# Two chained GroupNorm attention blocks, four heads then one, over images

A Trainium2 kernel in raw Bass, and a series of changes to it. Each change is traced through the code, then its result is given.

Each body `i` has an x phase, which scores block 0 of image `i` over four heads and eight key tiles, and a y phase, which from body 1 on scores block 1 of image `i - 1`. GroupNorm, projections, row maxima and softmax sums run as background steps spread between those scores, and they share the two PSUM banks of `work`. The tensor, vector and sync engines walk the same step lists: the tensor engine raises `work_full` once per work step, and the vector engine raises `work_free` when it has evacuated the bank. The scalar engine writes exponentials into `sum0`, `sum1` and a ring of ten `probs` slots, GPSIMD and the vector engine add them up, and the tensor engine accumulates the value products in `acc`. `qs` and `ks` have two copies by image parity, and their first 96 partitions are filled by the `stack` DMAs, while `sum1` shares its bytes with `part[0]`.

## The inputs

The reference program's inputs, by name, type and shape:

~~~text
x: float32 [16, 128, 32, 32]
L0_conv_gn_scale: float32 [128]
L0_conv_gn_bias: float32 [128]
L0_conv_Wq: float32 [128, 128]
L0_conv_bq: float32 [128]
L0_conv_Wk: float32 [128, 128]
L0_conv_bk: float32 [128]
L0_conv_Wv: float32 [128, 128]
L0_conv_bv: float32 [128]
L0_conv_Wp: float32 [128, 128]
L0_conv_bp: float32 [128]
L1_conv_gn_w: float32 [128]
L1_conv_gn_b: float32 [128]
L1_conv_qkv_w: float32 [384, 128]
L1_conv_qkv_b: float32 [384]
L1_conv_proj_w: float32 [128, 128]
L1_conv_proj_b: float32 [128]
~~~

## The kernel

This version passes the check below.

~~~python
from contextlib import ExitStack
import math
import concourse.bass as bass
from concourse import mybir
F32 = mybir.dt.float32
F32R = mybir.dt.float32r
ALU = mybir.AluOpType
ACT = mybir.ActivationFunctionType
AX = mybir.AxisListType
C = 128
N = 1024
HALF = 512
KT = N // C
HEADS = 4
DH = C // HEADS
SPLIT = 3 * DH
SHIFT = 2
NVEC = 12
P_RING = 10
SCALE = 1.0 / math.sqrt(C)
EPS = (1e-6, 1e-5)
WQ, WK, WV, WP = range(4)
GAMMA, BETA, BQ, BK, BV, BP = range(6)
MAXES_IN_X = 20
def background_x(i, images):
    own, nxt, last = i - 1, i + 1, i - 2
    has_own = not isinstance(i, int) or 0 <= own < images
    has_last = not isinstance(i, int) or 0 <= last < images
    has_next = not isinstance(i, int) or nxt < images
    steps = []
    if has_next:
        steps += [("stats0", nxt, 0)]
    if has_last:
        steps += [("sums1", last, 0), ("sums1", last, 1)]
    if has_own:
        steps += [("q1", own, 0), ("q1", own, 1), ("k1", own, 0), ("k1", own, 1)]
    if has_next:
        steps += [("mean0", nxt, 0)]
    if has_own:
        steps += [("v1", own, 0), ("v1", own, 1)]
    if has_next:
        steps += [("var0", nxt, 0)]
    if has_own:
        steps += [("max1", own, n) for n in range(4)]
    if has_next:
        steps += [("norm0", nxt, 0), ("q0", nxt, 0), ("q0", nxt, 1), ("k0", nxt, 0), ("k0", nxt, 1)]
    if has_last:
        steps += [("recip1", last, 0)]
    if has_own:
        steps += [("max1", own, n) for n in range(4, 8)]
    if has_next:
        steps += [("v0", nxt, 0), ("v0", nxt, 1)]
    if has_own:
        steps += [("max1", own, n) for n in range(8, 16)]
    if has_last:
        steps += [("scale1", last, 0)]
    if has_own:
        steps += [("gather1", own, 0), ("shift1", own, 0)]
    if has_last:
        steps += [("proj1", last, 0), ("proj1", last, 1)]
    if has_next:
        steps += [("max0", nxt, n) for n in range(MAXES_IN_X)]
    return steps
def background_y(i, images):
    nxt = i + 1
    has_this = not isinstance(i, int) or i < images
    has_next = not isinstance(i, int) or nxt < images
    count = MAXES_IN_X
    steps = []
    def maxes(n):
        nonlocal count
        found = [("max0", nxt, count + m) for m in range(n)] if has_next else []
        count += n
        return found
    total = 2 * KT * HEADS
    steps += maxes(6)
    if has_this:
        steps += [("sums0", i, 0), ("sums0", i, 1)]
    steps += maxes(12)
    if has_this:
        steps += [("recip0", i, 0)]
    steps += maxes(6)
    if has_this:
        steps += [("scale0", i, 0)]
    steps += maxes(1)
    if has_this:
        steps += [("proj0", i, 0), ("proj0", i, 1), ("stats1", i, 0)]
    steps += maxes(2)
    if has_this:
        steps += [("mean1", i, 0)]
    steps += maxes(2)
    if has_this:
        steps += [("var1", i, 0)]
    steps += maxes(3)
    if has_this:
        steps += [("norm1", i, 0)]
    steps += maxes(total - count)
    if has_next:
        steps += [("gather0", nxt, 0), ("shift0", nxt, 0)]
    return steps
def background_start():
    return ([("stats0", 0, 0), ("mean0", 0, 0), ("var0", 0, 0), ("norm0", 0, 0),
             ("q0", 0, 0), ("q0", 0, 1), ("k0", 0, 0), ("k0", 0, 1), ("v0", 0, 0), ("v0", 0, 1)]
            + [("max0", 0, n) for n in range(2 * KT * HEADS)] + [("gather0", 0, 0), ("shift0", 0, 0)])
WORK = ("sums", "q", "k", "v", "mean", "var", "max", "shift", "proj")
def uses_work(step):
    return step[0][:-1] in WORK
def work_count(steps):
    return sum(map(uses_work, steps))
def bass_two_attention_blocks(nc, x, weights, vectors, constants, out):
    images = x.shape[0]
    x_dram = x.rearrange("b c h w -> b c (h w)")
    out_dram = out.rearrange("b c h w -> b c (h w)")
    per_body = work_count(background_x(5, images)) + work_count(background_y(5, images))
    def work_before_x(i):
        if isinstance(i, int) and i < 2:
            at = work_count(background_start())
            for n in range(i):
                at += work_count(background_x(n, images)) + work_count(background_y(n, images))
            return at
        if isinstance(i, int) and i >= images:
            at = work_before_x(images - 1)
            for n in range(images - 1, i):
                at += work_count(background_x(n, images)) + work_count(background_y(n, images))
            return at
        return work_before_x(1) + work_count(background_x(1, images)) \
            + work_count(background_y(1, images)) + (i - 2) * per_body
    def work_before_y(i, xs):
        return work_before_x(i) + work_count(xs)
    def before_x(i, x_count, y_count):
        return 0 if isinstance(i, int) and i == 0 else (x_count + y_count) * i - y_count
    def before_y(i, x_count, y_count):
        if isinstance(i, int) and i >= images:
            return before_x(i, x_count, y_count)
        return before_x(i, x_count, y_count) + x_count
    def scores_before(i, y):
        return (before_y if y else before_x)(i, KT * HEADS, KT)
    def ring_before(i, y):
        return (before_y if y else before_x)(i, (KT - 1) * HEADS, KT - 1)
    def pv_before(i, y):
        return (before_y if y else before_x)(i, KT, KT)
    POOL_HEADS = HEADS - 1
    def pool_adds_before(i, y):
        return (before_y if y else before_x)(i, (KT - 1) * POOL_HEADS, KT - 1)
    def saved_before(i, y):
        return (before_y if y else before_x)(i, 1, 1)
    def ring_slot(i, parity, y, n):
        j = i if isinstance(i, int) else 2 + parity
        return (ring_before(j, y) + n) % P_RING
    with ExitStack() as ctx:
        def sb(name, shape, dt=F32):
            return ctx.enter_context(nc.sbuf_tensor(name, shape, dt))
        def ps(name, shape, dt=F32):
            return ctx.enter_context(nc.psum_tensor(name, shape, dt))
        def sem(name):
            return ctx.enter_context(nc.semaphore(name))
        wts = sb("wts", [C, 8, C])
        vecs = sb("vecs", [C, NVEC])
        consts = sb("consts", [C, 3, C])
        ones = sb("ones", [C, C], F32R)
        minus_half = sb("minus_half", [C, 1])
        xin = sb("xin", [C, 2, N])
        x1 = sb("x1", [C, 2, N])
        xh = sb("xh", [C, N])
        part = [sb(n, [C, N], F32R) for n in ("q_hi", "q_lo", "k_hi", "k_lo")]
        qs = [sb(f"q_stack{p}", [C, HEADS, N], F32R) for p in range(2)]
        ks = [sb(f"k_stack{p}", [C, HEADS, N], F32R) for p in range(2)]
        part1 = [sb(n, [C, N], F32R) for n in ("q1_hi", "q1_lo", "k1_hi", "k1_lo")]
        shift1 = sb("shift1", [C, N], F32R)
        v0 = sb("v0", [C, 2, KT, C])
        v1 = sb("v1", [C, KT, C])
        probs = sb("probs", [C, P_RING, N])
        sum0 = sb("sum0", [C, HEADS, N])
        sum1 = part[0][:, :].bitcast(F32)
        mix = sb("mix", [C, N])
        rb = sb("rb", [C, N])
        compact = [sb(f"compact{b}", [C, h * KT]) for b, h in ((0, HEADS), (1, 1))]
        halfmax = [sb(f"halfmax{b}", [C, h * KT, 2]) for b, h in ((0, HEADS), (1, 1))]
        rowmax = [sb(f"rowmax{b}", [C, h * KT]) for b, h in ((0, HEADS), (1, 1))]
        neg = [sb(n, [HEADS * KT, C], F32R) for n in ("neg_hi", "neg_lo")]
        stats = [sb(f"stats{b}", [C, 2, 6]) for b in range(2)]
        mv = [sb(f"mv{b}", [C, 2]) for b in range(2)]
        gn = [sb(f"gn{b}", [C, 8]) for b in range(2)]
        proj_bias = sb("proj_bias", [C, 2])
        DIFF, GMEAN, VARIN, VAREPS, RSTD, GAIN, MG, OFFSET = range(8)
        sums_dram = [nc.dram_tensor(f"sums_dram{b}", (h, N), F32).ap() for b, h in ((0, HEADS), (1, 1))]
        recip_dram = [nc.dram_tensor(f"recip_dram{b}", (h, N), F32).ap() for b, h in ((0, HEADS), (1, 1))]
        score = [ps(f"score{n}", [C, N]) for n in range(2)]
        acc = ps("acc", [C, N])
        work = [ps(f"work{n}", [C, HALF]) for n in range(2)]
        const_loaded = sem("const_loaded")
        pool_ready = sem("pool_ready")
        bias_ready = sem("bias_ready")
        x_loaded = sem("x_loaded")
        work_full = sem("work_full")
        work_free = sem("work_free")
        hi_done = [sem(f"hi_done{b}") for b in range(2)]
        neg_done = [sem(f"neg_done{b}") for b in range(2)]
        dve_setup = sem("dve_setup")
        gn_chain = [sem(f"gn_chain{b}") for b in range(2)]
        GN_CHAIN = 10
        rstd_done = [sem(f"rstd_done{b}") for b in range(2)]
        stacked = sem("stacked")
        STACK_DMAS = 6 * HEADS
        rowmax_done = [sem(f"rowmax_done{b}") for b in range(2)]
        shift_loaded = [sem(f"shift_loaded{b}") for b in range(2)]
        score_full = sem("score_full")
        probs_done = sem("probs_done")
        pv_done = sem("pv_done")
        pool_added = sem("pool_added")
        dve_added = sem("dve_added")
        saved = sem("saved")
        sums_out = [sem(f"sums_out{b}") for b in range(2)]
        sums_in = [sem(f"sums_in{b}") for b in range(2)]
        recip_done = [sem(f"recip_done{b}") for b in range(2)]
        recip_out = [sem(f"recip_out{b}") for b in range(2)]
        rb_loaded = [sem(f"rb_loaded{b}") for b in range(2)]
        scaled = [sem(f"scaled{b}") for b in range(2)]
        x1_done = sem("x1_done")
        stored = sem("stored")
        def w(b, which):
            return wts[:, 4 * b + which, :]
        def vec(b, which):
            return vecs[:, 6 * b + which:6 * b + which + 1]
        identity = consts[:, 0, :]
        def halves(h):
            return slice(HALF * h, HALF * (h + 1))
        def tile(t):
            return slice(C * t, C * (t + 1))
        def head(h):
            return slice(DH * h, DH * (h + 1))
        def position(steps, base, name, arg):
            n = 0
            for s in steps:
                if s[0] == name and s[2] == arg:
                    return base + n
                n += uses_work(s)
            return None
        def x_position(i, name, arg):
            return position(background_x(i, images), work_before_x(i), name, arg)
        def y_position(i, name, arg):
            return position(background_y(i, images), work_before_y(i, background_x(i, images)), name, arg)
        def work_parity(i, parity, y):
            j = i if isinstance(i, int) else 2 + parity
            return (work_before_y(j, background_x(j, images)) if y else work_before_x(j)) % 2
        def spread(steps, gaps):
            cut = [len(steps) * g // gaps for g in range(gaps + 1)]
            return [steps[a:b] for a, b in zip(cut, cut[1:])]
        def gaps_x(i):
            return spread(background_x(i, images), KT * HEADS)
        Y_FILLED = 14
        def gaps_y(i):
            return spread(background_y(i, images), Y_FILLED) + [[]] * (2 * KT - Y_FILLED)
        def parity_of(s, parity):
            name, b = s[0][:-1], int(s[0][-1])
            same = name in ("sums", "recip", "scale", "proj") or (b == 1 and name in ("stats", "mean", "var", "norm"))
            return parity if same else 1 - parity
        def bodies(engine, body):
            body(0, 0)
            body(1, 1)
            with engine.Fori(1, images // 2 - 1) as pair:
                body(2 * pair, 0)
                body(2 * pair + 1, 1)
            body(images - 2, 0)
            body(images - 1, 1)
        block = ctx.enter_context(nc.Block())
        @block.sync
        def _(sp):
            sp.dma_start(xin[:, 0, :], x_dram[0]).then_inc(x_loaded, 16)
            sp.dma_start(wts[:, :, :], weights).then_inc(const_loaded, 16)
            sp.dma_start(vecs[:, :], vectors).then_inc(const_loaded, 16)
            sp.dma_start(consts[:, :, :], constants).then_inc(const_loaded, 16)
            sp.dma_start(xin[:, 1, :], x_dram[1]).then_inc(x_loaded, 16)
            def stack(img, par, which, evacuated):
                sp.wait_ge(work_free, evacuated + 1)
                hi, lo = part[2 * which], part[2 * which + 1]
                dst = (qs, ks)[which][par]
                for group, src in enumerate((hi, lo, hi) if which == 0 else (hi, hi, lo)):
                    for h in range(HEADS):
                        sp.dma_start(dst[DH * group:DH * (group + 1), h, :].bitcast(F32),
                                     src[head(h), :].bitcast(F32)).then_inc(stacked, 16)
            def step(s, par, at):
                name, img, arg = s
                b = int(name[-1])
                name = name[:-1]
                if name == "q" and b == 0 and arg == 1:
                    stack(img, par, 0, at)
                elif name == "k" and b == 0 and arg == 1:
                    stack(img, par, 1, at)
                elif name == "shift":
                    sp.wait_ge(work_free, at + 1)
                    if b == 0:
                        dst = qs[par]
                        rows = [dst[SPLIT + n:SPLIT + n + 1, :, :].rearrange("p h (t n) -> p (h t) n", t=KT)
                                for n in range(SHIFT)]
                    else:
                        if not (isinstance(img, int) and img == 0):
                            sp.wait_ge(score_full, scores_before(img, True) + KT)
                        rows = [shift1[n:n + 1, :].rearrange("p (t n) -> p t n", t=KT) for n in range(SHIFT)]
                    for dst, src in zip(rows, neg):
                        sp.dma_start(dst.bitcast(F32), src[0:(HEADS if b == 0 else 1) * KT, :].bitcast(F32)).then_inc(shift_loaded[b], 16)
                elif name == "sums" and arg == 1:
                    sp.wait_ge(work_free, at + 1)
                    heads = HEADS if b == 0 else 1
                    for h in range(heads):
                        sp.dma_start(sums_dram[b][h:h + 1, :], rb[DH * h:DH * h + 1, :]).then_inc(sums_out[b], 16)
                    sp.wait_ge(sums_out[b], 16 * heads * (img + 1))
                    sp.dma_start(compact[b][:, :].rearrange("p (h e) -> p h e", h=heads),
                                 sums_dram[b].rearrange("h (p e) -> p h e", p=C)).then_inc(sums_in[b], 16)
                elif name == "recip":
                    heads = HEADS if b == 0 else 1
                    sp.wait_ge(recip_done[b], img + 1)
                    sp.dma_start(recip_dram[b].rearrange("h (p e) -> p h e", p=C),
                                 compact[b][:, :].rearrange("p (h e) -> p h e", h=heads)).then_inc(recip_out[b], 16)
                    sp.wait_ge(recip_out[b], 16 * (img + 1))
                    rows = C // heads
                    for h in range(heads):
                        sp.dma_start(rb[rows * h:rows * (h + 1), :],
                                     recip_dram[b][h:h + 1, :].to_broadcast([rows, N])).then_inc(rb_loaded[b], 16)
                elif name == "proj" and arg == 1:
                    sp.wait_ge(work_free, at + 1)
                    if b == 1:
                        sp.dma_start(out_dram[img], x1[:, par, :]).then_inc(stored, 16)
                    elif not (isinstance(img, int) and img + 2 >= images):
                        sp.dma_start(xin[:, par, :], x_dram[img + 2]).then_inc(x_loaded, 16)
            def run(steps, base, parity):
                n = base
                for s in steps:
                    step(s, parity_of(s, parity), n)
                    n = n + uses_work(s)
            run(background_start(), 0, 1)
            def body(i, parity):
                xs = background_x(i, images)
                run(xs, work_before_x(i), parity)
                run(background_y(i, images), work_before_y(i, xs), parity)
            bodies(sp, body)
            run(background_x(images, images), work_before_x(images), 0)
            run(background_x(images + 1, images), work_before_x(images + 1), 1)
            sp.wait_ge(stored, 16 * images)
        @block.gpsimd
        def _(pool):
            fills = [(ones[:, :].bitcast(F32), 1.0), (minus_half[:, :], -0.5), (shift1[:, :].bitcast(F32), 0.0)]
            fills += [(ks[p][SPLIT:C, :, :].bitcast(F32), 1.0) for p in range(2)]
            for n, (dst, value) in enumerate(fills):
                if n:
                    pool.wait_ge(pool_ready, n)
                pool.memset(dst, value).then_inc(pool_ready, 1)
            def rstd(b, img):
                pool.wait_ge(gn_chain[b], GN_CHAIN * img + 6)
                pool.tensor_tensor(gn[b][:, RSTD:RSTD + 1], gn[b][:, VAREPS:VAREPS + 1], minus_half[:, :],
                                   ALU.pow).then_inc(rstd_done[b], 1)
            def add(i, parity, y, kt, h):
                pool.wait_ge(probs_done, scores_before(i, y) + (kt if y else HEADS * kt + h) + 1)
                n = kt - 1 if y else HEADS * (kt - 1) + h
                total = sum1[:, :] if y else sum0[:, h, :]
                if kt == 1:
                    pool.wait_ge(pv_done, pv_before(i, y) + 1)
                else:
                    pool.wait_ge(pool_added, pool_adds_before(i, y) + (kt - 2 if y else POOL_HEADS * (kt - 2) + h) + 1)
                pool.tensor_tensor(total, total, probs[:, ring_slot(i, parity, y, n), :],
                                   ALU.add).then_inc(pool_added, 1)
            pool.wait_ge(pool_ready, 5)
            rstd(0, 0)
            RSTD_AT = 3
            def body(i, parity):
                if not (isinstance(i, int) and i + 1 >= images):
                    rstd(0, i + 1)
                for kt in range(1, KT):
                    for h in range(POOL_HEADS):
                        add(i, parity, False, kt, h)
                if not (isinstance(i, int) and i == 0):
                    for kt in range(1, KT):
                        add(i, parity, True, kt, 0)
                        if kt == RSTD_AT:
                            rstd(1, i)
                else:
                    rstd(1, i)
            bodies(pool, body)
            for kt in range(1, KT):
                add(images, 0, True, kt, 0)
        @block.scalar
        def _(act):
            def exp(i, parity, y, kt, h):
                n = kt if y else HEADS * kt + h
                act.wait_ge(score_full, scores_before(i, y) + n + 1)
                if kt == 0:
                    dst = sum1[:, :] if y else sum0[:, h, :]
                    if y and not (isinstance(i, int) and i == 1):
                        act.wait_ge(work_full, x_position(i, "sums1", 1) + 1)
                    if y:
                        act.wait_ge(stacked, 16 * STACK_DMAS * (images if isinstance(i, int) and i + 2 > images else i + 2))
                    if not y and h == 0 and not (isinstance(i, int) and i == 0):
                        act.wait_ge(work_full, y_position(i - 1, "sums0", 1) + 1)
                else:
                    r = n - 1 if y else n - HEADS
                    free_probs(i, y, r)
                    dst = probs[:, ring_slot(i, parity, y, r), :]
                act.activation(dst, score[n % 2][:, :], ACT.Exp, scale=SCALE).then_inc(probs_done, 1)
            def free_probs(i, y, r):
                u = r - P_RING
                per_x = (KT - 1) * HEADS
                if y and u < 0 and not (isinstance(i, int) and i >= images):
                    y, u = False, u + per_x
                elif u < 0:
                    if isinstance(i, int) and i <= 1:
                        if i == 0:
                            return
                        i, y, u = 0, False, u + per_x
                    else:
                        i, y, u = i - 1, True, u + KT - 1
                        if u < 0:
                            y, u = False, u + per_x
                if y:
                    act.wait_ge(pv_done, pv_before(i, True) + u + 2)
                    act.wait_ge(pool_added, pool_adds_before(i, True) + u + 1)
                    return
                kt, h = u // HEADS + 1, u % HEADS
                act.wait_ge(pv_done, pv_before(i, False) + kt + 1)
                if h < POOL_HEADS:
                    act.wait_ge(pool_added, pool_adds_before(i, False) + POOL_HEADS * (kt - 1) + h + 1)
                else:
                    act.wait_ge(dve_added, (KT - 1) * i + kt)
            def save(i, y):
                act.wait_ge(pv_done, pv_before(i, y) + KT)
                if y:
                    if not (isinstance(i, int) and i >= images):
                        act.wait_ge(work_full, y_position(i, "proj0", 1) + 1)
                    else:
                        act.wait_ge(work_full, x_position(i, "proj1", 1) + 1)
                elif not (isinstance(i, int) and i < 2):
                    act.wait_ge(work_full, x_position(i, "proj1", 1) + 1)
                act.copy(mix[:, :], acc[:, :]).then_inc(saved, 1)
            def body(i, parity):
                for kt in range(KT):
                    for h in range(HEADS):
                        exp(i, parity, False, kt, h)
                    if kt == 0 and not (isinstance(i, int) and i < 2):
                        save(i - 1, True)
                if isinstance(i, int) and i == 0:
                    save(0, False)
                    return
                for kt in range(KT):
                    exp(i, parity, True, kt, 0)
                    if kt == 0:
                        save(i, False)
            bodies(act, body)
            save(images - 1, True)
            for kt in range(KT):
                exp(images, 0, True, kt, 0)
            save(images, True)
        @block.vector
        def _(dve):
            def step(s, par, at, bank):
                name, img, arg = s
                b = int(name[-1])
                name = name[:-1]
                chain = gn_chain[b]
                g = gn[b]
                first = isinstance(img, int) and img == 0
                def col(n):
                    return g[:, n:n + 1]
                def full():
                    dve.wait_ge(work_full, at + 1)
                if name == "stats":
                    src = xin[:, par, :] if b == 0 else x1[:, par, :]
                    if b == 0:
                        dve.wait_ge(x_loaded, 16 * (img + 1))
                    else:
                        dve.wait_ge(x1_done, 2 * (img + 1))
                    for h in range(2):
                        dve.bn_stats(stats[b][:, h, :], src[:, halves(h)]).then_inc(chain, 1)
                    dve.wait_ge(chain, GN_CHAIN * img + 2)
                    dve.tensor_copy(col(GAIN), stats[b][:, 0, 0:1])
                    dve.bn_aggr(mv[b][:, :], stats[b][:, :, :]).then_inc(chain, 1)
                elif name == "mean":
                    full()
                    dve.tensor_tensor(col(DIFF), mv[b][:, 0:1], work[bank][:, 0:1], ALU.subtract).then_inc(chain, 1)
                    dve.tensor_copy(col(GMEAN), work[bank][:, 0:1]).then_inc(work_free, 1)
                    dve.wait_ge(chain, GN_CHAIN * img + 4)
                    dve.scalar_tensor_tensor(out=col(VARIN), in0=col(DIFF), scalar=col(DIFF), in1=mv[b][:, 1:2],
                                             op0=ALU.mult, op1=ALU.add).then_inc(chain, 1)
                elif name == "var":
                    full()
                    dve.tensor_scalar(col(VAREPS), work[bank][:, 0:1], EPS[b], None, ALU.add).then_inc(chain, 1)
                    dve.wait_ge(chain, GN_CHAIN * img + 6)
                    dve.tensor_copy(col(MG), work[bank][:, 0:1]).then_inc(work_free, 1)
                elif name == "norm":
                    dve.wait_ge(rstd_done[b], img + 1)
                    dve.tensor_tensor(col(GAIN), col(RSTD), vec(b, GAMMA), ALU.mult).then_inc(chain, 1)
                    dve.wait_ge(chain, GN_CHAIN * img + 7)
                    dve.tensor_tensor(col(MG), col(GMEAN), col(GAIN), ALU.mult).then_inc(chain, 1)
                    dve.wait_ge(chain, GN_CHAIN * img + 8)
                    dve.tensor_tensor(col(OFFSET), vec(b, BETA), col(MG), ALU.subtract).then_inc(chain, 1)
                    dve.wait_ge(chain, GN_CHAIN * img + 9)
                    src = xin[:, par, :] if b == 0 else x1[:, par, :]
                    dve.tensor_scalar(xh[:, :], src, col(GAIN), col(OFFSET), ALU.mult, ALU.add).then_inc(chain, 1)
                elif name in ("q", "k"):
                    full()
                    which = 0 if name == "q" else 1
                    if b == 0:
                        hi, lo = part[2 * which], part[2 * which + 1]
                        if arg == 0 and not first:
                            dve.wait_ge(stacked, 16 * STACK_DMAS * img)
                        if name == "q" and arg == 0 and not (isinstance(img, int) and img < 2):
                            dve.wait_ge(score_full, scores_before(img - 2, False) + KT * HEADS)
                    else:
                        hi, lo = part1[2 * which], part1[2 * which + 1]
                        if name == "q" and arg == 0 and not first:
                            dve.wait_ge(score_full, scores_before(img, True) + KT)
                    bias = vec(b, BQ if which == 0 else BK)
                    dve.tensor_scalar(hi[:, halves(arg)], work[bank][:, :], bias, None, ALU.add).then_inc(hi_done[b], 1)
                    dve.wait_ge(hi_done[b], 4 * img + 2 * which + arg + 1)
                    dve.scalar_tensor_tensor(out=lo[:, halves(arg)], in0=work[bank][:, :], scalar=bias,
                                             in1=hi[:, halves(arg)].bitcast(F32), op0=ALU.add,
                                             op1=ALU.subtract).then_inc(work_free, 1)
                elif name == "v":
                    full()
                    if b == 0 and arg == 0 and not (isinstance(img, int) and img < 2):
                        dve.wait_ge(pv_done, pv_before(img - 2, False) + KT)
                    if b == 1 and arg == 0 and not first:
                        dve.wait_ge(pv_done, pv_before(img, True) + KT)
                    dst = v0[:, par, :, :] if b == 0 else v1[:, :, :]
                    dve.tensor_copy(dst[:, 4 * arg:4 * arg + 4, :].rearrange("p t n -> p (t n)"),
                                    work[bank][:, :]).then_inc(work_free, 1)
                elif name == "max":
                    full()
                    dve.tensor_reduce(halfmax[b][:, arg // 2, arg % 2:arg % 2 + 1], work[bank][:, :], AX.X,
                                      ALU.max).then_inc(work_free, 1)
                elif name == "gather":
                    dve.wait_ge(work_free, at)
                    dve.tensor_reduce(rowmax[b][:, :], halfmax[b][:, :, :], AX.X, ALU.max).then_inc(rowmax_done[b], 1)
                elif name == "shift":
                    full()
                    rows = (HEADS if b == 0 else 1) * KT
                    src = work[bank][0:rows, 0:C]
                    neg_hi, neg_lo = (n[0:rows, :] for n in neg)
                    if b == 1:
                        dve.wait_ge(shift_loaded[0], 32 * (images if isinstance(img, int) and img + 2 > images else img + 2))
                    elif not (isinstance(img, int) and img < 2):
                        dve.wait_ge(shift_loaded[1], 32 * (img - 1))
                    elif not first:
                        dve.wait_ge(shift_loaded[0], 32 * img)
                    dve.tensor_scalar(neg_hi, src, -1.0, None, ALU.mult).then_inc(neg_done[b], 1)
                    dve.wait_ge(neg_done[b], img + 1)
                    dve.scalar_tensor_tensor(out=neg_lo, in0=src, scalar=-1.0, in1=neg_hi.bitcast(F32),
                                             op0=ALU.mult, op1=ALU.subtract).then_inc(work_free, 1)
                elif name == "sums":
                    full()
                    dve.tensor_copy(rb[:, halves(arg)], work[bank][:, :]).then_inc(work_free, 1)
                elif name == "recip":
                    dve.wait_ge(sums_in[b], 16 * (img + 1))
                    dve.reciprocal(compact[b][:, :], compact[b][:, :]).then_inc(recip_done[b], 1)
                elif name == "scale":
                    dve.wait_ge(rb_loaded[b], 16 * (HEADS if b == 0 else 1) * (img + 1))
                    dve.wait_ge(saved, saved_before(img, False) + 1 if b == 0 else saved_before(img + 1, True) + 1)
                    dve.tensor_tensor(mix[:, :], mix[:, :], rb[:, :], ALU.mult).then_inc(scaled[b], 1)
                elif name == "proj":
                    full()
                    dst = x1[:, par, halves(arg)]
                    if b == 0 and arg == 0 and not (isinstance(img, int) and img < 2):
                        dve.wait_ge(stored, 16 * (img - 1))
                    res = xin[:, par, halves(arg)] if b == 0 else dst
                    dve.scalar_tensor_tensor(out=dst, in0=work[bank][:, :], scalar=proj_bias[:, b:b + 1], in1=res,
                                             op0=ALU.add, op1=ALU.add).then_inc(work_free, 1)
                    if b == 0:
                        dve.wait_ge(work_free, at + 1)
                        dve.tensor_scalar(dst, dst, math.sqrt(0.5), None, ALU.mult).then_inc(x1_done, 1)
            def add(i, parity, kt):
                h = HEADS - 1
                dve.wait_ge(probs_done, scores_before(i, False) + HEADS * kt + h + 1)
                if kt == 1:
                    dve.wait_ge(pv_done, pv_before(i, False) + 1)
                else:
                    dve.wait_ge(dve_added, (KT - 1) * i + kt - 1)
                dve.tensor_tensor(sum0[:, h, :], sum0[:, h, :], probs[:, ring_slot(i, parity, False, HEADS * (kt - 1) + h), :],
                                  ALU.add).then_inc(dve_added, 1)
            dve.wait_ge(const_loaded, 48)
            for b in range(2):
                dve.wait_ge(bias_ready, b + 1)
                dve.tensor_tensor(proj_bias[:, b:b + 1], acc[:, HALF * b:HALF * b + 1], vec(b, BP),
                                  ALU.add).then_inc(dve_setup, 1)
            dve.wait_ge(dve_setup, 2)
            def run(steps, at, bank, parity):
                for s in steps:
                    step(s, parity_of(s, parity), at, bank)
                    if uses_work(s):
                        at, bank = at + 1, 1 - bank
                return at, bank
            run(background_start(), 0, 0, 1)
            def body(i, parity):
                at, bank = work_before_x(i), work_parity(i, parity, False)
                for g, steps in enumerate(gaps_x(i)):
                    at, bank = run(steps, at, bank, parity)
                    if g % HEADS == HEADS - 1 and g // HEADS >= 2:
                        add(i, parity, g // HEADS - 1)
                for g, steps in enumerate(gaps_y(i)):
                    at, bank = run(steps, at, bank, parity)
                    if g == 0:
                        add(i, parity, KT - 1)
            bodies(dve, body)
            run(background_x(images, images), work_before_x(images), work_parity(images, 0, False), 0)
            run(background_x(images + 1, images), work_before_x(images + 1), work_parity(images + 1, 1, False), 1)
        @block.tensor
        def _(pe):
            def step(s, par, at, bank):
                name, img, arg = s
                b = int(name[-1])
                name = name[:-1]
                out_bank = work[bank]
                if not uses_work(s):
                    return
                if not (isinstance(at, int) and at < 2):
                    pe.wait_ge(work_free, at - 1)
                if name == "mean":
                    pe.wait_ge(gn_chain[b], GN_CHAIN * img + 3)
                    mm = pe.matmul(out_bank[:, 0:1], consts[:, 1 + b, :], mv[b][:, 0:1], start=True, stop=True)
                elif name == "var":
                    pe.wait_ge(gn_chain[b], GN_CHAIN * img + 5)
                    mm = pe.matmul(out_bank[:, 0:1], consts[:, 1 + b, :], gn[b][:, VARIN:VARIN + 1], start=True, stop=True)
                elif name in ("q", "k"):
                    pe.wait_ge(gn_chain[b], GN_CHAIN * img + 10)
                    mm = pe.matmul(out_bank[:, :], w(b, WQ if name == "q" else WK), xh[:, halves(arg)], start=True, stop=True)
                elif name == "v":
                    for t in range(4):
                        mm = pe.matmul(out_bank[:, tile(t)], xh[:, tile(4 * arg + t)], w(b, WV), start=True, stop=True)
                elif name == "max":
                    t, half = arg // 2, arg % 2
                    if b == 0:
                        h, t = t // KT, t % KT
                        if arg == 0:
                            pe.wait_ge(stacked, 16 * STACK_DMAS * (img + 1))
                        mm = pe.matmul(out_bank[:, :], qs[par][0:SPLIT, h, tile(t)], ks[par][0:SPLIT, h, halves(half)],
                                       start=True, stop=True)
                    else:
                        if arg == 0:
                            pe.wait_ge(hi_done[1], 4 * (img + 1))
                        mm = pe.matmul(out_bank[:, :], part1[0][:, tile(t)], part1[2][:, halves(half)], start=True, stop=True)
                elif name == "shift":
                    pe.wait_ge(rowmax_done[b], img + 1)
                    rows = (HEADS if b == 0 else 1) * KT
                    mm = pe.transpose(out_bank[0:rows, 0:C], rowmax[b][:, :], identity)
                elif name == "sums":
                    if b == 0:
                        pe.wait_ge(pool_added, pool_adds_before(img, False) + (KT - 1) * POOL_HEADS)
                        pe.wait_ge(dve_added, (KT - 1) * (img + 1))
                        for h in range(HEADS):
                            mm = pe.matmul(out_bank[head(h), :], ones[:, 0:DH].bitcast(F32), sum0[:, h, halves(arg)], start=True,
                                           stop=True, tile_position=(0, DH * h))
                    else:
                        pe.wait_ge(pool_added, pool_adds_before(img + 1, True) + KT - 1)
                        mm = pe.matmul(out_bank[:, :], ones[:, :].bitcast(F32), sum1[:, halves(arg)], start=True, stop=True)
                elif name == "proj":
                    pe.wait_ge(scaled[b], img + 1)
                    mm = pe.matmul(out_bank[:, :], w(b, WP), mix[:, halves(arg)], start=True, stop=True)
                mm.then_inc(work_full, 1)
            def scores0(i, parity, kt, h):
                n = HEADS * kt + h
                if kt == 0 and h == 0:
                    pe.wait_ge(shift_loaded[0], 32 * (i + 1))
                if not (isinstance(i, int) and i == 0 and n < 2):
                    pe.wait_ge(probs_done, scores_before(i, False) + n - 1)
                for half in range(2):
                    mm = pe.matmul(score[n % 2][:, halves(half)], ks[parity][0:SPLIT + SHIFT, h, tile(kt)],
                                   qs[parity][0:SPLIT + SHIFT, h, halves(half)], start=True, stop=True)
                mm.then_inc(score_full, 1)
            def scores1(i, kt):
                if kt == 0:
                    pe.wait_ge(shift_loaded[1], 32 * i)
                pe.wait_ge(probs_done, scores_before(i, True) + kt - 1)
                q_hi, q_lo, k_hi, k_lo = part1
                for half in range(2):
                    dst = score[kt % 2][:, halves(half)]
                    pe.matmul(dst, k_hi[:, tile(kt)], q_hi[:, halves(half)], start=True, stop=False)
                    pe.matmul(dst, k_hi[:, tile(kt)], q_lo[:, halves(half)], start=False, stop=False)
                    pe.matmul(dst, k_lo[:, tile(kt)], q_hi[:, halves(half)], start=False, stop=False)
                    mm = pe.matmul(dst, ones[:, :], shift1[:, halves(half)], start=False, stop=True)
                mm.then_inc(score_full, 1)
            def pv(i, parity, y, kt, half):
                if half == 0:
                    pe.wait_ge(probs_done, scores_before(i, y) + (kt + 1 if y else HEADS * (kt + 1)))
                    if kt == 0 and not (isinstance(i, int) and i == 0):
                        pe.wait_ge(saved, saved_before(i, y))
                for h in range(1 if y else HEADS):
                    if y:
                        dst, v = acc[:, halves(half)], v1[:, kt, :]
                        src = sum1[:, halves(half)] if kt == 0 else probs[:, ring_slot(i, parity, True, kt - 1), halves(half)]
                        where = None
                    else:
                        dst, v = acc[head(h), halves(half)], v0[:, parity, kt, head(h)]
                        src = sum0[:, h, halves(half)] if kt == 0 else \
                            probs[:, ring_slot(i, parity, False, HEADS * (kt - 1) + h), halves(half)]
                        where = (0, DH * h)
                    mm = pe.matmul(dst, v, src, start=kt == 0, stop=kt == KT - 1, tile_position=where)
                if half == 1:
                    mm.then_inc(pv_done, 1)
            pe.wait_ge(const_loaded, 48)
            for b in range(2):
                pe.matmul(acc[:, HALF * b:HALF * b + 1], w(b, WP), vec(b, BV), start=True, stop=True).then_inc(bias_ready, 1)
            pe.wait_ge(dve_setup, 2)
            pe.wait_ge(pool_ready, 5)
            def run(steps, at, bank, parity):
                for s in steps:
                    step(s, parity_of(s, parity), at, bank)
                    if uses_work(s):
                        at, bank = at + 1, 1 - bank
                return at, bank
            run(background_start(), 0, 0, 1)
            def body(i, parity):
                at, bank = work_before_x(i), work_parity(i, parity, False)
                gaps = gaps_x(i)
                for kt in range(KT):
                    if kt > 0:
                        before = (i, parity, False, kt - 1)
                    elif isinstance(i, int) and i < 2:
                        before = (0, 0, False, KT - 1) if i == 1 else None
                    else:
                        before = (i - 1, 1 - parity, True, KT - 1)
                    if isinstance(i, int) and i == 1 and kt == 0:
                        before = None
                    for h in range(HEADS):
                        scores0(i, parity, kt, h)
                        at, bank = run(gaps[HEADS * kt + h], at, bank, parity)
                        if h % 2 and before:
                            pv(*before, h // 2)
                gaps = gaps_y(i)
                if isinstance(i, int) and i == 0:
                    for half in range(2):
                        pv(i, parity, False, KT - 1, half)
                    for steps in gaps:
                        at, bank = run(steps, at, bank, parity)
                    return
                for kt in range(KT):
                    scores1(i, kt)
                    before = (i, parity, True, kt - 1) if kt else (i, parity, False, KT - 1)
                    for half in range(2):
                        at, bank = run(gaps[2 * kt + half], at, bank, parity)
                        pv(*before, half)
            bodies(pe, body)
            for half in range(2):
                pv(images - 1, 1, True, KT - 1, half)
            run(background_x(images, images), work_before_x(images), work_parity(images, 0, False), 0)
            for kt in range(KT):
                scores1(images, kt)
                if kt:
                    for half in range(2):
                        pv(images, 0, True, kt - 1, half)
            for half in range(2):
                pv(images, 0, True, KT - 1, half)
            run(background_x(images + 1, images), work_before_x(images + 1), work_parity(images + 1, 1, False), 1)
def kernel(**inputs):
    import numpy as np
    import concourse.bacc as bacc
    from concourse.bass_utils import run_bass_kernel_spmd as run
    a = {k: np.ascontiguousarray(v) for k, v in inputs.items()}
    wq1, wk1, wv1 = a["L1_conv_qkv_w"].reshape(3, C, C)
    weights = np.ascontiguousarray(np.stack(
        [a["L0_conv_Wq"], a["L0_conv_Wk"], a["L0_conv_Wv"], a["L0_conv_Wp"],
         wq1.T, wk1.T, wv1.T, a["L1_conv_proj_w"].T], axis=1))
    bq1, bk1, bv1 = a["L1_conv_qkv_b"].reshape(3, C)
    vectors = np.ascontiguousarray(np.stack(
        [a["L0_conv_gn_scale"], a["L0_conv_gn_bias"], a["L0_conv_bq"], a["L0_conv_bk"], a["L0_conv_bv"],
         a["L0_conv_bp"], a["L1_conv_gn_w"], a["L1_conv_gn_b"], bq1, bk1, bv1, a["L1_conv_proj_b"]], axis=1))
    channel = np.arange(C)
    constants = np.stack(
        [np.eye(C)] + [(channel[:, None] // g == channel[None, :] // g) / g for g in (C // 32, C // 8)],
        axis=1).astype(np.float32)
    arrays = {"x_dram": a["x"], "weights_dram": weights, "vectors_dram": vectors,
              "constants_dram": np.ascontiguousarray(constants)}
    nc = bacc.Bacc("TRN2", target_bir_lowering=False, num_devices=1)
    args = [nc.dram_tensor(n, v.shape, mybir.dt.from_np(v.dtype), kind="ExternalInput").ap() for n, v in arrays.items()]
    out = nc.dram_tensor("out_0_dram", a["x"].shape, F32, kind="ExternalOutput").ap()
    bass_two_attention_blocks(nc, *args, out)
    return run(nc, [arrays], core_ids=[0]).results[0]["out_0_dram"]
~~~

## The check

Each version is built for the chip and then run in the instruction-level simulator with its race detector on. The run must end, and the outputs must be finite and agree with the reference within bounds. A version can fail by a data race (a PSUM bank conflict among them), a semaphore race, a deadlock, NaN or inf, wrong values, a read of memory that it has not written, or a refusal by the build. The simulator fills memory that was never written with NaN and refuses most reads of bytes that still belong to an earlier tile.

## Change 1, to the kernel above

~~~diff
--- before.py
+++ after.py
@@ -284,6 +284,8 @@
                 b = int(name[-1])
                 name = name[:-1]
                 if name == "q" and b == 0 and arg == 1:
+                    if not (isinstance(img, int) and img < 2):
+                        sp.wait_ge(score_full, scores_before(img - 2, False) + KT * HEADS)
                     stack(img, par, 0, at)
                 elif name == "k" and b == 0 and arg == 1:
                     stack(img, par, 1, at)
@@ -319,6 +321,7 @@
                                      recip_dram[b][h:h + 1, :].to_broadcast([rows, N])).then_inc(rb_loaded[b], 16)
                 elif name == "proj" and arg == 1:
                     sp.wait_ge(work_free, at + 1)
+                    sp.wait_ge(const_loaded, 48)
                     if b == 1:
                         sp.dma_start(out_dram[img], x1[:, par, :]).then_inc(stored, 16)
                     elif not (isinstance(img, int) and img + 2 >= images):
@@ -470,7 +473,7 @@
                     for h in range(2):
                         dve.bn_stats(stats[b][:, h, :], src[:, halves(h)]).then_inc(chain, 1)
                     dve.wait_ge(chain, GN_CHAIN * img + 2)
-                    dve.tensor_copy(col(GAIN), stats[b][:, 0, 0:1])
+                    dve.wait_ge(const_loaded, 48)
                     dve.bn_aggr(mv[b][:, :], stats[b][:, :, :]).then_inc(chain, 1)
                 elif name == "mean":
                     full()
@@ -501,8 +504,6 @@
                         hi, lo = part[2 * which], part[2 * which + 1]
                         if arg == 0 and not first:
                             dve.wait_ge(stacked, 16 * STACK_DMAS * img)
-                        if name == "q" and arg == 0 and not (isinstance(img, int) and img < 2):
-                            dve.wait_ge(score_full, scores_before(img - 2, False) + KT * HEADS)
                     else:
                         hi, lo = part1[2 * which], part1[2 * which + 1]
                         if name == "q" and arg == 0 and not first:
~~~

The wait on `score_full` moves from the vector engine's `q` step to the sync engine's `q` step before `stack`, a `const_loaded` wait joins the sync `proj` step, and another replaces the copy into `col(GAIN)` in `stats`. Two things are to be checked: whether `qs` and `ks` are overwritten only after `scores0` of two images earlier has read them, and whether `bn_aggr` reads `stats[b]` only after both `bn_stats` finish.

For `img` of 2 or more, `q0` stands in the body of `img - 1`. `qs[par]` and `ks[par]` were last read by the 32 `scores0` calls of `img - 2`, two matmuls each, and the second carries `mm.then_inc(score_full, 1)`. The awaited `scores_before(img - 2, False) + KT * HEADS`, which is 0 + 32 for image 2, therefore needs the last of those calls. The sync engine waits for it before the 12 DMAs into `qs` and issues the 12 into `ks` later in its stream, so both follow the reads. The vector step itself writes `part`, whose `stack` reads stay covered by `dve.wait_ge(stacked, 16 * STACK_DMAS * img)`.

Each `bn_stats` carries `.then_inc(chain, 1)`, and each image adds 10. At `dve.wait_ge(chain, GN_CHAIN * img + 2)` the vector engine has issued exactly 10·img + 2 increments, so the wait needs both `bn_stats`, and `bn_aggr` reads finished data. The added `const_loaded` waits ask for 48, which the three loads of 16 supply. `norm` still writes `col(GAIN)` before reading it.

Verdict: it passes the check.

Result: the version passed the check.

## Change 2, to the kernel above

~~~diff
--- before.py
+++ after.py
@@ -501,8 +501,6 @@
                         hi, lo = part[2 * which], part[2 * which + 1]
                         if arg == 0 and not first:
                             dve.wait_ge(stacked, 16 * STACK_DMAS * img)
-                        if name == "q" and arg == 0 and not (isinstance(img, int) and img < 2):
-                            dve.wait_ge(score_full, scores_before(img - 2, False) + KT * HEADS)
                     else:
                         hi, lo = part1[2 * which], part1[2 * which + 1]
                         if name == "q" and arg == 0 and not first:
~~~

The vector engine's `q` step for block 0 no longer waits on `score_full` before it evacuates the first half. Two things are to be checked: whether the `stack` DMAs write `qs[par]` and `ks[par]` only after `scores0` of two images earlier has read them, and whether writes to `part[0]`, which `sum1` aliases, come only after every reader of `sum1` has finished.

`stack` starts with `sp.wait_ge(work_free, evacuated + 1)`. The vector engine's `lo` instruction raises that count after `full()`, which waits for the `q` matmul of the same position. For image 2 the second `q` step is position 165, in body 1, while the 64 `scores0` matmuls of image 0 are issued in body 0. The Trainium skill, page "TensorE: Matmul & The Clock Gate", says that matmuls start and complete in program order. `work_full` at 166 thus follows all 64, `work_free` at 166 follows that, and the DMAs into `ks[par]` wait for 168. Each later image has the same one-body distance, so both stacks are written after their readers.

`sum1` is used by seven GPSIMD adds, the `kt == 0` products of `pv` and two `sums1` matmuls. In body `i` both `sums1` steps precede `q0`, and they wait for `pool_adds_before(img + 1, True) + KT - 1`, all seven adds. The `pv` matmuls were issued in body `i - 1`. The `q` matmul follows them all, so `full()` puts the write to `part[0]` after every reader.

Verdict: it passes the check.

Result: the version passed the check.

## Change 3, on top of change 1

~~~diff
--- before.py
+++ after.py
@@ -284,8 +284,6 @@
                 b = int(name[-1])
                 name = name[:-1]
                 if name == "q" and b == 0 and arg == 1:
-                    if not (isinstance(img, int) and img < 2):
-                        sp.wait_ge(score_full, scores_before(img - 2, False) + KT * HEADS)
                     stack(img, par, 0, at)
                 elif name == "k" and b == 0 and arg == 1:
                     stack(img, par, 1, at)
~~~

The sync engine's `q` step no longer waits on `score_full` before `stack`, so neither it nor the vector engine's block 0 `q` step holds that wait. Two things are to be checked: whether `work_free` and `work_full` order the `stack` writes to `qs[par]` after the `scores0` reads of two images earlier, and whether the later `stack` into `ks[par]` is ordered after those reads too.

`qs[par]` of image 3 was last read by `scores0` of image 1, whose 64 matmuls are issued in the x phase of body 1. The `q` steps of image 3 stand in body 2 at work positions 268 and 269. Matmuls complete in program order, so `work_full` reaches 270 only after those 64. The vector engine's `full()` waits for that count, its `lo` instruction then raises `work_free` to 270, and `stack` begins with `sp.wait_ge(work_free, evacuated + 1)`, which is 270. The chain from tensor to vector to sync engine puts the 12 DMAs into `qs[par]` after the reads.

`ks[par]` is the stationary operand of the same `scores0` calls. Its `stack` belongs to position 271 and waits for `work_free` of 272, two increments later, each raised behind its own `full()`. The sync engine also issues these 12 DMAs after those for `qs`. The `max0` matmuls of image 1, the other readers of both stacks, were issued before its first `scores0`. Both stacks are overwritten only after their readers end.

Verdict: it passes the check.

Result: the version passed the check.

## Change 4, on top of change 1

~~~diff
--- before.py
+++ after.py
@@ -364,7 +364,6 @@
                                    ALU.add).then_inc(pool_added, 1)
             pool.wait_ge(pool_ready, 5)
             rstd(0, 0)
-            RSTD_AT = 3
             def body(i, parity):
                 if not (isinstance(i, int) and i + 1 >= images):
                     rstd(0, i + 1)
@@ -374,10 +373,7 @@
                 if not (isinstance(i, int) and i == 0):
                     for kt in range(1, KT):
                         add(i, parity, True, kt, 0)
-                        if kt == RSTD_AT:
-                            rstd(1, i)
-                else:
-                    rstd(1, i)
+                rstd(1, i)
             bodies(pool, body)
             for kt in range(1, KT):
                 add(images, 0, True, kt, 0)
~~~

The GPSIMD call `rstd(1, i)` moves from the `kt == RSTD_AT` point of the second `add` loop to after that loop, and runs there for every image. Two things are to be checked: whether each `probs_done` count the loop awaits can be reached before `rstd_done[1]` releases `norm1`, and whether `rstd_done[1]` still rises once per image in step with `gn_chain[1]`.

`background_y(1, images)` starts at work position 203 and has 56 steps, four to each of 14 gaps. `norm1` of image 1 is in gap 10, between positions 240 and 241. While the vector engine waits there for `rstd_done[1]` of 2, `work_free` stands at 241. The tensor engine passes position 242, but at 243, the first of gap 11, `pe.wait_ge(work_free, at - 1)` asks for 242. Gap 11 lies in `kt` 5, ahead of `scores1(1, 6)`.

`scores_before(1, True)` is 64, so GPSIMD's add at `kt` 6 awaits `probs_done` of 71. Scores 0 to 5 allow only 70, and the next exponential needs `scores1(1, 6)`.

`rstd(1, i)` is still called once per body, and its wait for `gn_chain[1]` of 16 is met by `var1` at position 237, so that count is in step. The call for image 1 nevertheless stands behind the loop. GPSIMD waits for the scalar engine, the scalar engine for the tensor engine, the tensor engine for the vector engine, and the vector engine for GPSIMD. The circle is closed and the kernel deadlocks.

Verdict: it deadlocks.

Result: the version deadlocked.

~~~text
DeadlockException: Deadlock detected!
simulate(): machine quiescent with 52 timeline(s) still parked — deadlock:
  core 0 I-1561: parked on SemWait { wait: SyncWait { sync_type: semaphore, id: 120, ant_name: Some("score_full"), wait_mode: sem_ge_imm, wait_value: Some(71), wait_reg: None }, receive_overhead_ns: 4 }
  core 0 I-180: parked on SemWait { wait: SyncWait { sync_type: semaphore, id: 105, ant_name: Some("work_free"), wait_mode: sem_ge_imm, wait_value: Some(254), wait_reg: None }, receive_overhead_ns: 0 }
  core 0 I-3343: parked on SemWait { wait: SyncWait { sync_type: semaphore, id: 114, ant_name: Some("rstd_done1"), wait_mode: sem_ge_imm, wait_value: Some(2), wait_reg: None }, receive_overhead_ns: 7 }
[cut]
~~~

## Change 5, on top of change 1

~~~diff
--- before.py
+++ after.py
@@ -504,6 +504,8 @@
                         hi, lo = part[2 * which], part[2 * which + 1]
                         if arg == 0 and not first:
                             dve.wait_ge(stacked, 16 * STACK_DMAS * img)
+                        if name == "q" and arg == 0 and not (isinstance(img, int) and img < 2):
+                            dve.wait_ge(score_full, scores_before(img - 2, False) + KT * HEADS)
                     else:
                         hi, lo = part1[2 * which], part1[2 * which + 1]
                         if name == "q" and arg == 0 and not first:
~~~

The vector engine's block 0 `q` step again waits on `score_full` before its first half, while the sync engine keeps its own wait before `stack`. Two things are to be checked: whether the tensor engine can reach the awaited `score_full` count without a `work_free` increment that this wait holds back, and whether `qs[par]` is overwritten only after `scores0` of two images earlier has read it.

In the `q` step `full()` comes first and waits for `work_full` of `at + 1`, raised by the `q` matmul of image `img`. That matmul is issued in the body of `img - 1`, after all 32 `scores0` calls in the body of `img - 2`, and matmuls complete in program order. For image 2 it stands at position 164 in body 1, while the awaited `score_full` of 0 + 32 is complete when body 0 ends its x phase. When the vector engine reaches the added wait, the count already stands, so no `work_free` increment is held back and no circle can form.

The sync engine takes the same count before `stack`. Each `scores0` call raises `score_full` once, on its last matmul, so `scores_before(img - 2, False) + KT * HEADS` includes every read of `qs[par]` by that image. `stack` then waits for `work_free` of `evacuated + 1`, 166 for image 2, before it copies `part`. The 12 DMAs into `qs[par]` follow both waits, and those into `ks[par]` follow them in the same stream, so nothing is overwritten early.

Verdict: it passes the check.

Result: the version passed the check.
